# A change to a kernel

A Trainium2 kernel in Tile. Each change is traced through the code before it is run; then its result is given, and at the end why.

## The inputs

The reference program's inputs, by name, type and shape:

~~~text
x: float32 [16, 48, 48, 96]
L0_conv_in_proj_w: float32 [384, 96]
L0_conv_conv_w: float32 [3, 3, 1, 192]
L0_conv_conv_b: float32 [192]
L0_conv_x_proj_w: float32 [4, 38, 192]
L0_conv_dt_proj_w: float32 [4, 192, 6]
L0_conv_dt_proj_b: float32 [4, 192]
L0_conv_A_log: float32 [4, 192, 16]
L0_conv_Ds: float32 [4, 192]
L0_conv_out_proj_w: float32 [96, 192]
L0_conv_e1_w: float32 [384, 192]
L0_conv_e1_b: float32 [384]
L0_conv_bn1_g: float32 [384]
L0_conv_bn1_b: float32 [384]
L0_conv_bn1_m: float32 [384]
L0_conv_bn1_v: float32 [384]
L0_conv_e2_w: float32 [3, 3, 1, 384]
L0_conv_e2_b: float32 [384]
L0_conv_bn2_g: float32 [384]
L0_conv_bn2_b: float32 [384]
L0_conv_bn2_m: float32 [384]
L0_conv_bn2_v: float32 [384]
L0_conv_e3_w: float32 [96, 384]
L0_conv_e3_b: float32 [96]
L0_conv_se1_w: float32 [48, 96]
L0_conv_se1_b: float32 [48]
L0_conv_se2_w: float32 [96, 48]
L0_conv_se2_b: float32 [96]
L0_ffn_W1: float32 [384, 96]
L0_ffn_b1: float32 [384]
L0_ffn_W2: float32 [96, 384]
L0_ffn_b2: float32 [96]
L1_conv_in_proj_w: float32 [384, 96]
L1_conv_conv_w: float32 [192, 1, 3, 3]
L1_conv_conv_b: float32 [192]
L1_conv_x_proj_w: float32 [4, 38, 192]
L1_conv_dt_proj_w: float32 [4, 192, 6]
L1_conv_dt_proj_b: float32 [4, 192]
L1_conv_A_logs: float32 [768, 16]
L1_conv_Ds: float32 [768]
L1_conv_out_norm_g: float32 [192]
L1_conv_out_norm_b: float32 [192]
L1_conv_out_proj_w: float32 [96, 192]
L1_ffn_W1: float32 [384, 96]
L1_ffn_b1: float32 [384]
L1_ffn_W2: float32 [96, 384]
L1_ffn_b2: float32 [96]
~~~

## The kernel

This version passes the check below. Parts that the changes do not touch are left out, as marked.

~~~python
# ... lines 1 to 5 stand in the diff
from concourse import mybir
from concourse._compat import with_exitstack
# ... lines 8 to 14 stand in the diff
AX = mybir.AxisListType
NB = 16
HW = 48
L = HW * HW
DM = 96
DI = 192
NS = 16
DR = 6
NT = L // 128
HID = 384
PW = HW + 2
SUB = 384
CH = 2 * SUB
NCH = L // CH
ND = 32
NG = 4
GROUPS = NS // NG
STEPS = 2 * NCH * 12 * GROUPS
SHARE = (1, 0, 0, 0)
_P = np.arange(128)
KK = np.stack([np.zeros(128, int), (_P >= 64).astype(int), np.ones(128, int)])
DD = np.stack([_P, np.where(_P < 64, 128 + _P, _P), np.where(_P < 64, _P, 64 + _P)])
DB = 128 + _P % 64
class Pack:
    def __init__(self):
        self.at, self.n, self.parts = {}, 0, []
    def add(self, name, a):
        a = np.asarray(a)
        a = a.reshape(a.shape[0], -1)
        self.at[name] = (self.n, a.shape[1], a.shape[0])
        self.n += a.shape[1]
        self.parts.append(a)
    def array(self):
        out = np.zeros((128, self.n), np.float32)
        for (at, width, rows), a in zip(self.at.values(), self.parts):
            out[:rows, at : at + width] = a
        return out
def pack_scan(pk, t, in_proj_w, conv_w, conv_b, x_proj_w, dt_proj_w, dt_proj_b, a_log, ds, out_w):
# ... lines 53 to 55 left out
    pk.add(t + "wza", wt[:, DI : DI + 128])
    pk.add(t + "wzb", wt[:, DI + 128 :])
    pk.add(t + "cw", np.concatenate([conv_w[:128], conv_w[DB]], 1))
    pk.add(t + "cb", np.stack([conv_b[:128], conv_b[DB]], 1))
    wbc = np.zeros((128, 3, 4, NS, 2), np.float32)
    wdt = np.zeros((128, 3, 4, DR), np.float32)
    dtw = np.zeros((4, DR, 2, 3, 128), np.float32)
    vec = np.zeros((128, 2, 3), np.float32)
    dsv = np.zeros((128, 2, 3), np.float32)
    al = np.zeros((ND, NG, 2, 3, 4, GROUPS), np.float32)
    for pair in range(2):
        for j in range(3):
            k = 2 * pair + KK[j]
            rows = x_proj_w[k, :, DD[j]]
            for kk in range(2):
                on = KK[j] == kk
                wdt[on, j, 2 * pair + kk] = rows[on, :DR]
                wbc[on, j, 2 * pair + kk, :, 0] = rows[on, DR : DR + NS]
                wbc[on, j, 2 * pair + kk, :, 1] = rows[on, DR + NS :]
                dtw[2 * pair + kk, :, pair, j, on] = dt_proj_w[k, DD[j]][on]
            vec[:, pair, j] = dt_proj_b[k, DD[j]]
            dsv[:, pair, j] = ds[k, DD[j]]
            rates = a_log[k, DD[j]].reshape(4, ND, GROUPS, NG)
            al[:, :, pair, j] = rates.transpose(1, 3, 0, 2)
    pk.add(t + "wbc", wbc)
    pk.add(t + "wdt", wdt)
    pk.add(t + "dtw", dtw.reshape(4 * DR, -1))
    pk.add(t + "dtb", vec)
    pk.add(t + "ds", dsv)
# ... lines 85 to 89 left out
def folds():
    f = np.zeros((ND, NG, 4, 4, ND), np.float32)
    for i in range(4):
        for d in range(ND):
            f[d, :, i, i, d] = 1.0
    return f.reshape(128, 4 * 128)
def sub(ap):
    return ap.rearrange("p (q f) -> p q f", f=SUB)
def img(ap, w=HW):
    return ap.rearrange("p (h w) -> p h w", w=w)
def swapped(ap):
    return ap.rearrange("p (w h) -> p h w", h=HW)
NQ = L // SUB
PQ = SUB // HW
TQ = SUB // 128
class Net:
    def __init__(self, ctx, tc, wpack, at, b2, ffw):
        self.tc, self.nc = tc, tc.nc
        nc = self.nc
        pool = lambda name, **kw: ctx.enter_context(tc.tile_pool(name=name, **kw))
        self.const = pool("const", bufs=1)
        self.dram = pool("dram", bufs=1, space=bass.MemoryType.DRAM)
        self.small = pool("small", bufs=2)
# ... lines 113 to 120 stand in the diff
        self.w = self.const.tile([128, wpack.shape[1]], F32, name="wpack_sb")
        self.at = at
        half = wpack.shape[1] // 2
        nc.sync.dma_start(self.w[:, :half], wpack[:, :half])
        nc.scalar.dma_start(self.w[:, half:], wpack[:, half:])
        self.ident = self.const.tile([128, 128], F32, name="ident")
        make_identity(nc, self.ident)
        self.ones = self.const.tile([128, 128], F32, name="ones")
        nc.vector.memset(self.ones, 1.0)
        self.eps = {}
        for e in (1e-6, 1e-5):
            self.eps[e] = self.const.tile([128, 1], F32, name=f"eps{len(self.eps)}")
            nc.vector.memset(self.eps[e], e)
        self.a, self.skip = {}, {}
        for t in ("l0", "l1"):
            a = self.const.tile([128, 2 * 12 * GROUPS], F32, name=t + "_a")
            nc.scalar.activation(a, self.get(t + "al"), AF.Exp)
# ... lines 138 to 140 left out
            dv = self.get(t + "ds")
# ... lines 142 to 146 left out
        for t, bias in (("bn1", "e1b"), ("bn2", "e2b")):
            s = self.const.tile([128, 3], F32, name=t + "_s")
            nc.scalar.activation(s, self.get(t + "v"), AF.Sqrt, bias=self.eps[1e-5])
            nc.vector.reciprocal(s, s)
            nc.vector.tensor_tensor(s, s, self.get(t + "g"), ALU.mult)
            b = self.const.tile([128, 3], F32, name=t + "_b")
            nc.vector.tensor_tensor(b, self.get(bias), self.get(t + "m"), ALU.subtract)
            nc.vector.tensor_tensor(b, b, s, ALU.mult)
            nc.vector.tensor_tensor(b, b, self.get(t + "b"), ALU.add)
            self.bn[t] = (s, b)
        self.ow1 = {}
        for v, name in (("g", "ong"), ("b", "onb")):
            for i, half in enumerate("ab"):
                n = (128, 64)[i]
                o = self.const.tile([n, DM], F32, name=f"ow{half}{v}")
                nc.vector.tensor_scalar_mul(o, self.get("l1ow" + half), self.get(name)[:n, i : i + 1])
                self.ow1[v, half] = o
        self.ff = {}
        for i, t in enumerate(("l0", "l1")):
            st = self.bigt([128, HID + 3 * DM], "st")
            nc.sync.dma_start(st, ffw[:, i])
            w8 = self.const.tile([128, HID + 3 * DM], F8, name=t + "_w8")
            nc.vector.tensor_copy(w8, st, saturate=False)
            b8 = self.small.tile([128, 3], F8, name="b8")
            nc.vector.tensor_copy(b8, self.get(t + "b1"), saturate=False)
            b1 = self.const.tile([128, 3], F32, name=t + "_b1")
            nc.vector.tensor_copy(b1, b8)
            b2s = self.small.tile([128, DM], F32, name="b2s")
            nc.scalar.dma_start(b2s, b2[i : i + 1, :].broadcast_to([128, DM]))
            b28 = self.small.tile([128, DM], F8, name="b28")
            nc.vector.tensor_copy(b28, b2s, saturate=False)
            b2q = self.const.tile([128, DM], F16, name=t + "_b2")
            nc.vector.tensor_copy(b2q, b28)
            self.ff[t] = (w8, b1, b2q)
        self.taps = {}
        for name, w, at in (
# ... lines 183 to 189 left out
        ):
            dg = self.one.tile([128, 9, 128], F32, name="dg")
            for k in range(9):
                nc.vector.tensor_scalar_mul(dg[:, k, :], self.ident, self.get(w)[:, at + k : at + k + 1])
            d = self.dram.tile([128, 9 * 128], F32, name="taps_" + name)
            nc.sync.dma_start(d, dg.rearrange("p k m -> p (k m)"))
            self.taps[name] = d
        self.s = []
        for i in range(2):
            d = lambda name, shape: self.dram.tile(shape, F32, name=f"{name}_{i}")
            self.s.append(
                {
                    "x": d("x", [128, NT * DM]),
                    "xt": d("xt", [DM, L]),
                    "u": [d(f"u{j}", [128, L]) for j in range(3)],
                    "y": [d(f"y{j}", [128, L]) for j in range(3)],
                    "bc": d("bc", [4 * NS, NCH * 2 * CH]),
# ... lines 207 to 213 stand in the diff
    def bigt(self, shape, name, dt=F32):
# ... lines 215 to 252 stand in the diff
        p = self.bigt([128, PW * PW], name)
        nc.gpsimd.memset(p[:, : PW + 1], 0.0)
        sides = p[:, PW - 1 : PW - 1 + PW * (PW - 1)].rearrange("p (r w) -> p r w", w=PW)
        nc.gpsimd.memset(sides[:, :, 0:2], 0.0)
        nc.gpsimd.memset(p[:, PW * (PW - 1) :], 0.0)
# ... lines 258 to 268 stand in the diff
                nc.tensor.matmul(
                    img(o[:, :SUB]),
                    lhsT=dg[:, k, :],
                    rhs=img(p, PW)[:, PQ * q + i : PQ * q + i + PQ, j : j + HW],
# ... lines 273 to 315 stand in the diff
                    nc.scalar.activation(
                        swapped(u[2][64:])[:, PQ * q : PQ * q + PQ, :],
                        img(o[64:, :SUB]),
# ... lines 319 to 421 stand in the diff
                        lhsT=self.skip[t][:, j, :] if pair == 0 else self.ident,
                        rhs=first[:, q * SUB : (q + 1) * SUB],
# ... lines 424 to 491 stand in the diff
        s1, b1 = self.bn["bn1"]
# ... lines 493 to 546 stand in the diff
                for k, (y, w) in enumerate(terms):
                    nc.tensor.matmul(
                        o[:, i * DM : (i + 1) * DM],
                        lhsT=y[:, at : at + 128],
                        rhs=w,
# ... lines 552 to 557 stand in the diff
                nc.vector.tensor_tensor(xq, o[:, : TQ * DM], xq, ALU.add)
            else:
                for i in range(TQ):
                    at = TQ * q + i
                    nc.vector.scalar_tensor_tensor(
                        xq[:, i, :],
                        o[:, i * DM : (i + 1) * DM],
                        scale[:, at : at + 1],
                        xq[:, i, :],
# ... lines 567 to 589 stand in the diff
                nc.tensor.matmul(
                    o[:, i : i + 1],
                    lhsT=sq[:, i * 128 : (i + 1) * 128],
                    rhs=self.ones[: sq.shape[0], 0:1],
                    start=(k == 0),
# ... lines 595 to 602 stand in the diff
    def feed_forward(self, t, x):
        nc = self.nc
# ... lines 605 to 656 stand in the diff
        yield from self.before("l1", s, x)
    def final(self, i, out):
        nc, s = self.nc, self.s[i]
        ya, yb = yield from self.merge(s)
# ... lines 661 to 683 stand in the diff
    net = Net(ctx, tc, wpack, at, b2, ffw)
# ... lines 685 to 703 stand in the diff
        ("l0", i["L0_conv_conv_w"].reshape(9, DI).T, "A_log", "Ds"),
        ("l1", i["L1_conv_conv_w"].reshape(DI, 9), "A_logs", "Ds"),
    ):
        g = lambda n: i[f"L{t[1]}_conv_{n}"]
        pack_scan(
            pk,
            t,
            g("in_proj_w"),
            cw,
            g("conv_b"),
            g("x_proj_w"),
            g("dt_proj_w"),
            g("dt_proj_b"),
            g(al).reshape(4, DI, NS),
            g(ds).reshape(4, DI),
            g("out_proj_w"),
        )
        pk.add(t + "b1", cols(i[f"L{t[1]}_ffn_b1"]))
    g = lambda n: i[f"L0_conv_{n}"]
    for t in ("bn1", "bn2"):
        for v in "gbmv":
            pk.add(t + v, cols(g(f"{t}_{v}")))
    pk.add("e1b", cols(g("e1_b")))
    pk.add("e2b", cols(g("e2_b")))
    pk.add("e1a", g("e1_w").T[:128])
    pk.add("e1c", g("e1_w").T[128:])
    pk.add("e2w", g("e2_w").reshape(9, 3, 128).transpose(2, 1, 0))
    pk.add("e3w", g("e3_w").T.reshape(3, 128, DM).transpose(1, 0, 2))
# ... lines 732 to 740 left out
    for k in range(2):
        ffw[:DM, k, :HID] = i[f"L{k}_ffn_W1"].T
        ffw[:, k, HID:] = i[f"L{k}_ffn_W2"].T.reshape(3, 128, DM).transpose(1, 0, 2).reshape(128, 3 * DM)
    b2 = np.stack([i["L0_ffn_b2"], i["L1_ffn_b2"]])
    return pk, ffw, b2
def kernel(**inputs):
    import concourse.bacc as bacc
    from concourse.bass_utils import run_bass_kernel_spmd
    i = {k: np.asarray(v) for k, v in inputs.items()}
    pk, ffw, b2 = packed(i)
    x = np.ascontiguousarray(i["x"]).reshape(NB, L, DM)
    arrays = {
        "in_x_dram": x,
        "in_wpack_dram": pk.array(),
        "in_b2_dram": b2,
        "in_ffw_dram": ffw,
        "in_fold_dram": folds(),
    }
    nc = bacc.Bacc("TRN2", target_bir_lowering=False, num_devices=1)
    ap = {
        n: nc.dram_tensor(n, a.shape, mybir.dt.from_np(a.dtype), kind="ExternalInput").ap()
        for n, a in arrays.items()
    }
    out = nc.dram_tensor("out_0_dram", (NB, L, DM), F32, kind="ExternalOutput").ap()
    with tile.TileContext(nc) as tc:
        metaformer_kernel(
# ... lines 767 to 769 left out
            pk.at,
# ... lines 771 to 776 left out
    return r.results[0]["out_0_dram"].reshape(NB, HW, HW, DM)
~~~

## The check

Each version is built for the chip and then run in the instruction-level simulator with its race detector on. The run must end, and the outputs must be finite and agree with the reference within bounds. A version can fail by a data race, a semaphore race, a deadlock, NaN or inf, wrong values, a read of memory that it has not written, or a refusal by the build. The simulator fills memory that was never written with NaN and refuses most reads of bytes that still belong to an earlier tile. Tile gives a tile its slot at its first write; tiles of one tag take their slots in the order in which the code first writes them, while other ready work may be reordered; a deadlock over slots is found when the kernel is built.

## Change 1, to the kernel above

~~~diff
--- before.py
+++ after.py
@@ -1,5 +1,7 @@
+import collections
+import inspect
+import itertools
 from contextlib import ExitStack
-import ml_dtypes
 import numpy as np
 import concourse.bass as bass
 import concourse.tile as tile
@@ -8,7 +10,6 @@
 from concourse.masks import make_identity
 F32 = mybir.dt.float32
 F16 = mybir.dt.float16
-BF16 = mybir.dt.bfloat16
 F8 = mybir.dt.float8e5
 AF = mybir.ActivationFunctionType
 ALU = mybir.AluOpType
@@ -113,8 +114,7 @@
         self.sw = pool("sw", bufs=2)
         self.ps = pool("ps", bufs=2, space=bass.MemoryType.PSUM)
         self.psy = pool("psy", bufs=1, space=bass.MemoryType.PSUM)
-        self.xp = pool("xp", bufs=1)
-        self.big = pool("big", bufs=5)
+        self.big = pool("big", bufs=6)
         self.one = pool("one", bufs=1)
         self.work = pool("work", bufs=2)
         self.pq = pool("pq", bufs=2, space=bass.MemoryType.PSUM)
@@ -207,7 +207,6 @@
                     "dd": {(p, j): d(f"dd{p}{j}", [128, NCH * 2 * CH]) for p in range(2) for j in range(3)},
                 }
             )
-        self.turn = 0
     def get(self, name):
         at, width, rows = self.at[name]
         return self.w[:rows, at : at + width]
@@ -215,38 +214,81 @@
         return self.big.tile(shape, dt, name=name, tag="big")
     def pst(self, name="pst"):
         return self.pq.tile([128, 512], F32, name=name, tag="pq")
+    def piped(self, n, weight, *stages):
+        vals = [None] * n
+        for t in range(n + len(stages) - 1):
+            for k in reversed(range(len(stages))):
+                q = t - k
+                if 0 <= q < n:
+                    r = stages[k](q, vals[q])
+                    if inspect.isgenerator(r):
+                        r = yield from r
+                    vals[q] = r
+            yield weight if t < n else 1
+    def columns(self, weight, put, *terms):
+        nc = self.nc
+        def product(q, _):
+            o = self.pst()
+            for k, (w, y) in enumerate(terms):
+                nc.tensor.matmul(
+                    o[: w.shape[1], :SUB],
+                    lhsT=w,
+                    rhs=y[:, q * SUB : (q + 1) * SUB],
+                    start=(k == 0),
+                    stop=(k == len(terms) - 1),
+                )
+            return o
+        yield from self.piped(NQ, weight, product, put)
     def norm(self, x, eps):
         nc = self.nc
+        third = NT // 3
+        wide = [128, third, DM]
         m = self.small.tile([128, NT], F32, name="m")
         nc.vector.tensor_reduce(m, x, AX.X, ALU.add)
         nc.vector.tensor_scalar_mul(m, m, 1.0 / DM)
+        yield 3
         xm = self.bigt([128, NT, DM], "xm")
-        nc.gpsimd.tensor_tensor(xm, x, m.unsqueeze(2).broadcast_to([128, NT, DM]), ALU.subtract)
-        yield 6
+        for i in range(3):
+            at = slice(i * third, (i + 1) * third)
+            nc.gpsimd.tensor_tensor(
+                xm[:, at], x[:, at], m[:, at].unsqueeze(2).broadcast_to(wide), ALU.subtract
+            )
+            yield 2
+        yield 3
         sq = self.bigt([128, NT, DM], "sq")
         nc.scalar.activation(sq, xm, AF.Square)
+        yield 4
         s = self.small.tile([128, NT], F32, name="s")
         nc.vector.tensor_reduce(s, sq, AX.X, ALU.add)
-        yield 2
+        yield 3
         nc.scalar.activation(s, s, AF.Sqrt, bias=self.eps[eps], scale=1.0 / DM)
+        yield 5
         r = self.small.tile([128, NT], F32, name="r")
         nc.vector.reciprocal(r, s)
-        nc.gpsimd.tensor_tensor(xm, xm, r.unsqueeze(2).broadcast_to([128, NT, DM]), ALU.mult)
-        yield 4
+        yield 3
+        for i in range(3):
+            at = slice(i * third, (i + 1) * third)
+            nc.gpsimd.tensor_tensor(
+                xm[:, at], xm[:, at], r[:, at].unsqueeze(2).broadcast_to(wide), ALU.mult
+            )
+            yield 2
+        yield 3
         return xm
     def channels_first(self, xn, dt, name):
         nc = self.nc
         xt = self.bigt([DM, L], name, dt)
-        for q in range(NQ):
+        def turned(q, _):
             p = self.pst()
             for i in range(TQ):
                 nc.tensor.transpose(p[:DM, i * 128 : (i + 1) * 128], xn[:, TQ * q + i, :], self.ident)
+            return p
+        def put(q, p):
             out = xt[:, q * SUB : (q + 1) * SUB]
             if dt == F32:
                 nc.scalar.copy(out, p[:DM, :SUB])
             else:
                 nc.vector.tensor_copy(out, p[:DM, :SUB], saturate=False)
-            yield 1
+        yield from self.piped(NQ, 1.5, turned, put)
         return xt
     def padded(self, name):
         nc = self.nc
@@ -258,11 +300,13 @@
         return p
     def inside(self, p, q):
         return img(p, PW)[:, 1 + PQ * q : 1 + PQ + PQ * q, 1 : 1 + HW]
-    def conv(self, p, name, done):
-        nc = self.nc
+    def diagonals(self, name):
         dg = self.one.tile([128, 9, 128], F32, name="dg")
-        nc.sync.dma_start(dg.rearrange("p k m -> p (k m)"), self.taps[name])
-        for q in range(NQ):
+        self.nc.sync.dma_start(dg.rearrange("p k m -> p (k m)"), self.taps[name])
+        return dg
+    def conv(self, p, dg, put):
+        nc = self.nc
+        def nine(q, _):
             o = self.pst()
             for k in range(9):
                 i, j = divmod(k, 3)
@@ -273,43 +317,41 @@
                     start=(k == 0),
                     stop=(k == 8),
                 )
-            yield 6
-            done(q, o)
-            yield 0.8
+                if k in (1, 3, 5):
+                    yield 1.5
+            return o
+        yield from self.piped(NQ, 2, nine, put)
     def before(self, t, s, x):
         nc = self.nc
         xn = yield from self.norm(x, 1e-6)
         xt = yield from self.channels_first(xn, F32, "xt")
-        nc.scalar.dma_start(s["xt"], xt)
+        nc.sync.dma_start(s["xt"], xt)
         u = [None] * 3
         cb = self.get(t + "cb")
         for name, half in (("wxa", "a"), ("wxb", "b")):
+            dg = self.diagonals(t + half)
             p = self.padded(name)
-            for q in range(NQ):
-                o = self.pst()
-                nc.tensor.matmul(
-                    o[:, :SUB], lhsT=self.get(t + name), rhs=xt[:, q * SUB : (q + 1) * SUB], start=True, stop=True
-                )
+            def pixels(q, o):
                 nc.scalar.copy(self.inside(p, q), img(o[:, :SUB]))
-                yield 0.7
+            yield from self.columns(1.5, pixels, (self.get(t + name), xt))
             if half == "a":
                 u[0] = self.bigt([128, L], "u0")
-                def done(q, o):
+                def put(q, o):
                     nc.scalar.activation(
                         u[0][:, q * SUB : (q + 1) * SUB], o[:, :SUB], AF.Identity, bias=cb[:, 0:1]
                     )
-                yield from self.conv(p, t + half, done)
+                yield from self.conv(p, dg, put)
                 nc.scalar.activation(u[0], u[0], AF.Silu)
-                yield 1
+                yield 5
                 u[1] = self.bigt([128, L], "u1")
                 nc.scalar.copy(swapped(u[1][64:]), img(u[0][64:]))
-                yield 1
+                yield 3
                 u[2] = self.bigt([128, L], "u2")
                 nc.scalar.copy(swapped(u[2][:64]), img(u[0][:64]))
-                nc.scalar.dma_start(s["u"][0], u[0])
-                yield 1
+                nc.sync.dma_start(s["u"][0], u[0])
+                yield 3
             else:
-                def done(q, o):
+                def put(q, o):
                     nc.scalar.activation(
                         u[1][:64, q * SUB : (q + 1) * SUB], o[:64, :SUB], AF.Identity, bias=cb[:64, 1:2]
                     )
@@ -319,103 +361,115 @@
                         AF.Identity,
                         bias=cb[64:, 1:2],
                     )
-                yield from self.conv(p, t + half, done)
+                yield from self.conv(p, dg, put)
                 nc.scalar.activation(u[1][:64], u[1][:64], AF.Silu)
                 nc.scalar.activation(u[2][64:], u[2][64:], AF.Silu)
-                yield 1
+                yield 7
                 for j in (1, 2):
-                    nc.scalar.dma_start(s["u"][j], u[j])
+                    nc.sync.dma_start(s["u"][j], u[j])
         wbc = self.get(t + "wbc").rearrange("p (j m) -> p j m", j=3)
         wdt = self.get(t + "wdt").rearrange("p (j m) -> p j m", j=3)
         dts = self.bigt([4 * DR, L], "dts")
-        for c in range(NCH):
-            row = self.work.tile([128, CH], F32, name="row", tag="w3")
-            for q in range(2):
-                cs = slice(c * CH + q * SUB, c * CH + (q + 1) * SUB)
-                for w, m in ((wdt, 4 * DR), (wbc, 128)):
-                    o = self.pst()
-                    for j in range(3):
-                        nc.tensor.matmul(
-                            o[:m, :SUB], lhsT=w[:, j, :], rhs=u[j][:, cs], start=(j == 0), stop=(j == 2)
-                        )
-                    out = dts[:, cs] if m < 128 else row[:, q * SUB : (q + 1) * SUB]
-                    nc.scalar.copy(out, o[:m, :SUB])
-                    yield 2
-            to = s["bc"].rearrange("r (c w f) -> r c w f", c=NCH, w=2)[:, c]
-            nc.scalar.dma_start(to, row)
+        def put(q, o):
+            nc.scalar.copy(dts[:, q * SUB : (q + 1) * SUB], o[: 4 * DR, :SUB])
+        yield from self.columns(2, put, *((wdt[:, j, :], u[j]) for j in range(3)))
+        rows = {}
+        def put(q, o):
+            c, half = divmod(q, 2)
+            if half == 0:
+                rows[c] = self.work.tile([128, CH], F32, name="row", tag="w3")
+            nc.scalar.copy(rows[c][:, half * SUB : (half + 1) * SUB], o[:, :SUB])
+            if half == 1:
+                to = s["bc"].rearrange("r (c w f) -> r c w f", c=NCH, w=2)[:, c]
+                nc.sync.dma_start(to, rows[c])
+        yield from self.columns(2, put, *((wbc[:, j, :], u[j]) for j in range(3)))
         dtw = self.get(t + "dtw").rearrange("p (a m) -> p a m", m=128)
+        def inputs(pair, j, dl):
+            to = s["dd"][pair, j].rearrange("p (c w f) -> p c w f", c=NCH, w=2)
+            nc.sync.dma_start(to[:, :, 0, :], dl.rearrange("p (c f) -> p c f", c=NCH))
+            for c in range(NCH):
+                du = self.work.tile([128, CH], F32, name="du", tag="w3")
+                cs = slice(c * CH, (c + 1) * CH)
+                nc.gpsimd.tensor_tensor(du, dl[:, cs], u[j][:, cs], ALU.mult)
+                nc.sync.dma_start(to[:, c, 1, :], du)
+                yield 2
+        done = None
         for pair in range(2):
             for j in range(3):
                 col = 3 * pair + j
                 dl = self.bigt([128, L], "dl")
-                for q in range(NQ):
-                    o = self.pst()
-                    cs = slice(q * SUB, (q + 1) * SUB)
-                    nc.tensor.matmul(o[:, :SUB], lhsT=dtw[:, col, :], rhs=dts[:, cs], start=True, stop=True)
+                def put(q, o):
                     nc.scalar.activation(
-                        dl[:, cs], o[:, :SUB], AF.Identity, bias=self.get(t + "dtb")[:, col : col + 1]
+                        dl[:, q * SUB : (q + 1) * SUB],
+                        o[:, :SUB],
+                        AF.Identity,
+                        bias=self.get(t + "dtb")[:, col : col + 1],
                     )
-                    yield 0.7
+                yield from self.columns(1.5, put, (dtw[:, col, :], dts))
                 nc.scalar.activation(dl, dl, AF.Softplus)
-                to = s["dd"][pair, j].rearrange("p (c w f) -> p c w f", c=NCH, w=2)
-                nc.scalar.dma_start(to[:, :, 0, :], dl.rearrange("p (c f) -> p c f", c=NCH))
-                yield 1
-                for c in range(NCH):
-                    du = self.work.tile([128, CH], F32, name="du", tag="w3")
-                    cs = slice(c * CH, (c + 1) * CH)
-                    nc.gpsimd.tensor_tensor(du, dl[:, cs], u[j][:, cs], ALU.mult)
-                    nc.sync.dma_start(to[:, c, 1, :], du)
-                    yield 1.9
-    def scan(self, t, s):
-        nc = self.nc
-        rates = self.a[t].rearrange("p (a b i g) -> p a b i g", a=2, b=3, i=4)
+                yield 5
+                if done:
+                    yield from inputs(*done)
+                done = pair, j, dl
+        yield from inputs(*done)
+    def scans(self, phases):
+        nc, tc = self.nc, self.tc
         steps = []
-        for pair in range(2):
-            for c in range(NCH) if pair == 0 else reversed(range(NCH)):
-                for j in range(3):
-                    for i in range(4):
-                        for g in range(GROUPS):
-                            steps.append((pair, c, j, i, g))
-        held = {}
-        def loaded(pair, c, j, i, g):
-            if g == 0:
-                d = self.sw.tile([128, 2, CH], F32, name="d", bufs=4)
-                rows = s["dd"][pair, j][32 * i : 32 * i + 32, c * 2 * CH : (c + 1) * 2 * CH]
-                nc.sync.dma_start(
-                    d.rearrange("p w f -> p (w f)"), rows.unsqueeze(1).broadcast_to([ND, NG, 2 * CH])
-                )
-                held["d"] = d
-            kk = KK[j][32 * i]
-            if (j, i) in ((0, 0), (1, 2)):
-                b = self.sw.tile([128, 2, CH], F32, name="bc", bufs=6)
-                at = (2 * pair + kk) * NS + g * NG
-                rows = s["bc"][at : at + NG, c * 2 * CH : (c + 1) * 2 * CH]
-                nc.sync.dma_start(
-                    b.rearrange("p w f -> p (w f)"), rows.unsqueeze(0).broadcast_to([ND, NG, 2 * CH])
-                )
-                held["bc", g] = b
-            return held["d"], held["bc", g]
-        def begun(pair, c, j, i, g):
-            d, bc = loaded(pair, c, j, i, g)
+        for f, (t, s, _, _) in enumerate(phases):
+            for pair in range(2):
+                for c in range(NCH) if pair == 0 else reversed(range(NCH)):
+                    for j in range(3):
+                        for i in range(4):
+                            for g in range(GROUPS):
+                                steps.append((f, t, s, pair, c, j, i, g))
+        rates = {t: a.rearrange("p (a b i g) -> p a b i g", a=2, b=3, i=4) for t, a in self.a.items()}
+        todo = [work for _, _, work, _ in phases]
+        total = [w for _, _, _, w in phases]
+        given = [0.0] * len(phases)
+        ds, bcs, firsts, cur, pys = {}, {}, {}, {}, {}
+        folds = collections.deque()
+        kept = {"carry": None, "before": None}
+        def ready(f):
+            assert f == 0 or todo[f - 1] is None, "what a scan reads is not written yet"
+        def load_d(tile):
+            f, t, s, pair, c, j, i, g = steps[tile * GROUPS]
+            ready(f)
+            d = self.sw.tile([128, 2, CH], F32, name="d", bufs=4)
+            rows = s["dd"][pair, j][32 * i : 32 * i + 32, c * 2 * CH : (c + 1) * 2 * CH]
+            nc.sync.dma_start(d.rearrange("p w f -> p (w f)"), rows.unsqueeze(1).broadcast_to([ND, NG, 2 * CH]))
+            ds[tile] = d
+        def load_bc(block, g):
+            f, t, s, pair, c, j, i, _ = steps[block * 6 * GROUPS]
+            ready(f)
+            b = self.sw.tile([128, 2, CH], F32, name="bc", bufs=6)
+            at = (2 * pair + KK[j][32 * i]) * NS + g * NG
+            rows = s["bc"][at : at + NG, c * 2 * CH : (c + 1) * 2 * CH]
+            nc.sync.dma_start(b.rearrange("p w f -> p (w f)"), rows.unsqueeze(0).broadcast_to([ND, NG, 2 * CH]))
+            bcs[block, g] = b
+        def load_first(group):
+            f, t, s, pair, c, j, i, g = steps[group * 4 * GROUPS]
+            ready(f)
+            firsts[group] = self.sw.tile([128, CH], F32, name="first", bufs=1)
+            nc.sync.dma_start(firsts[group], s["u" if pair == 0 else "y"][j][:, c * CH : (c + 1) * CH])
+        def of(n):
+            return ds[n // GROUPS], bcs[n // (6 * GROUPS), n % GROUPS]
+        def decays(n):
+            f, t, s, pair, c, j, i, g = steps[n]
             a = self.ps.tile([128, 2, 512], F32, name="a", tag="ps").rearrange("p q f -> p (q f)")[:, :CH]
-            nc.scalar.activation(a, d[:, 0, :], AF.Exp, scale=rates[:, pair, j, i, g : g + 1])
+            nc.scalar.activation(a, of(n)[0][:, 0, :], AF.Exp, scale=rates[t][:, pair, j, i, g : g + 1])
+            cur["a", n] = a
+        def added(n):
+            d, bc = of(n)
             b = self.sw.tile([128, CH], F32, name="b", bufs=4)
             nc.gpsimd.tensor_tensor(b, d[:, 1, :], bc[:, 0, :], ALU.mult)
-            return a, b, bc[:, 1, :]
-        ready = [begun(*steps[0])]
-        before = carry = py = None
-        for n, (pair, c, j, i, g) in enumerate(steps):
-            if n + 1 < len(steps):
-                ready.append(begun(*steps[n + 1]))
-            a, b, cc = ready.pop(0)
-            cs = slice(c * CH, (c + 1) * CH)
-            if (j, i, g) == (0, 0, 0):
-                before = carry if c != (0, NCH - 1)[pair] else None
-                carry = self.sw.tile([128, 12 * GROUPS], F32, name="carry")
+            cur["b", n] = b
+        def folded(n, hc):
+            f, t, s, pair, c, j, i, g = steps[n]
+            group = n // (4 * GROUPS)
             if (i, g) == (0, 0):
                 py = self.psy.tile([128, 2, 512], F32, name="py")
-                first = self.sw.tile([128, CH], F32, name="first", bufs=1)
-                nc.sync.dma_start(first, s["u" if pair == 0 else "y"][j][:, cs])
+                pys[group] = py
+                first = firsts.pop(group)
                 for q in range(2):
                     nc.tensor.matmul(
                         py[:, q, :SUB],
@@ -424,68 +478,120 @@
                         start=True,
                         stop=False,
                     )
-            way = (lambda ap: ap) if pair == 0 else (lambda ap: ap[:, ::-1])
-            last = CH - 1 if pair == 0 else 0
-            at = (4 * j + i) * GROUPS + g
-            start = 0.0 if before is None else before[:, at : at + 1]
-            here = SHARE[self.turn % len(SHARE)] == 0
-            self.turn += 1
-            h = a if here else self.sw.tile([128, CH], F32, name="h")
-            nc.vector.tensor_tensor_scan(way(h), way(a), way(b), start, ALU.mult, ALU.add)
-            hc = self.sw.tile([128, CH], F32, name="hc", bufs=4)
-            (nc.vector if here else nc.gpsimd).tensor_tensor(hc, h, cc, ALU.mult)
-            if c != (NCH - 1, 0)[pair]:
-                nc.scalar.copy(carry[:, at : at + 1], h[:, last : last + 1])
+                if (group + 1) * 4 * GROUPS < len(steps):
+                    load_first(group + 1)
+            py = pys[group]
+            end = (i, g) == (3, GROUPS - 1)
             for q in range(2):
                 nc.tensor.matmul(
                     py[:, q, :SUB],
                     lhsT=self.fold[:, i, :],
                     rhs=hc[:, q * SUB : (q + 1) * SUB],
                     start=False,
-                    stop=((i, g) == (3, GROUPS - 1)),
+                    stop=end,
                 )
-            if (i, g) == (3, GROUPS - 1):
+            if end:
                 yt = self.sw.tile([128, CH], F32, name="yt", bufs=1)
                 nc.scalar.copy(sub(yt), py[:, :, :SUB])
-                nc.scalar.dma_start(s["y"][j][:, cs], yt)
-            yield
+                nc.sync.dma_start(s["y"][j][:, c * CH : (c + 1) * CH], yt)
+        def step(n):
+            f, t, s, pair, c, j, i, g = steps[n]
+            if (j, i, g) == (0, 0, 0):
+                kept["before"] = kept["carry"] if c != (0, NCH - 1)[pair] else None
+                kept["carry"] = self.sw.tile([128, 12 * GROUPS], F32, name="carry")
+            way = (lambda ap: ap) if pair == 0 else (lambda ap: ap[:, ::-1])
+            last = CH - 1 if pair == 0 else 0
+            at = (4 * j + i) * GROUPS + g
+            start = 0.0 if kept["before"] is None else kept["before"][:, at : at + 1]
+            a, b, cc = cur.pop(("a", n)), cur.pop(("b", n)), of(n)[1][:, 1, :]
+            here = SHARE[n % len(SHARE)] == 0
+            h = a if here else self.sw.tile([128, CH], F32, name="h")
+            nc.vector.tensor_tensor_scan(way(h), way(a), way(b), start, ALU.mult, ALU.add)
+            carried = None
+            if c != (NCH - 1, 0)[pair]:
+                carried = nc.scalar.copy(kept["carry"][:, at : at + 1], h[:, last : last + 1])
+            hc = self.sw.tile([128, CH], F32, name="hc", bufs=4)
+            def product():
+                return (nc.vector if here else nc.gpsimd).tensor_tensor(hc, h, cc, ALU.mult)
+            if here:
+                p = product()
+                if carried is not None:
+                    tc.declare_no_dep(p.ins, carried.ins, reason="both read h")
+                product = None
+            folds.append((n + (1 if here else 2), n, hc))
+            return product
+        blocks, tiles = len(steps) // (6 * GROUPS), len(steps) // GROUPS
+        bc_at = collections.defaultdict(list)
+        for block in range(blocks):
+            for g, slot in enumerate((-16, -16, -3, -2)):
+                bc_at[block * 6 * GROUPS + slot if block else -16].append((block, g))
+        load_first(0)
+        for n in range(-4 * GROUPS, len(steps) + 3):
+            for block, g in bc_at.get(n, ()):
+                load_bc(block, g)
+            if n % GROUPS == 0 and 0 <= n // GROUPS + 3 < tiles:
+                load_d(n // GROUPS + 3)
+            product = step(n) if 0 <= n < len(steps) else None
+            if 0 <= n + 2 < len(steps):
+                decays(n + 2)
+            if 0 <= n + 3 < len(steps):
+                added(n + 3)
+            if product:
+                product()
+            while folds and folds[0][0] <= n:
+                _, m, hc = folds.popleft()
+                folded(m, hc)
+            if 0 <= n < len(steps):
+                f = n // STEPS
+                share = (n % STEPS + 1) / (AHEAD * STEPS)
+                while todo[f] is not None and (given[f] < total[f] * share or share >= 1):
+                    w = next(todo[f], None)
+                    if w is None:
+                        todo[f] = None
+                    else:
+                        given[f] += w
     def merge(self, s):
         nc = self.nc
         y = []
         for j in range(3):
             y.append(self.bigt([128, L], f"y{j}"))
             nc.sync.dma_start(y[j], s["y"][j])
-        nc.gpsimd.tensor_tensor(img(y[0][:64]), img(y[0][:64]), swapped(y[2][:64]), ALU.add)
-        yield 5.5
-        nc.gpsimd.tensor_tensor(img(y[0][64:]), img(y[0][64:]), swapped(y[1][64:]), ALU.add)
-        yield 5.5
         low = self.bigt([64, L], "low")
         nc.scalar.copy(img(low), swapped(y[2][64:]))
-        yield 1
-        nc.gpsimd.tensor_tensor(y[1][:64], y[1][:64], low, ALU.add)
-        yield 5.5
+        yield 4
+        third = HW // 3
+        for into, of in ((img(y[0][:64]), swapped(y[2][:64])), (img(y[0][64:]), swapped(y[1][64:]))):
+            for i in range(3):
+                at = slice(i * third, (i + 1) * third)
+                nc.gpsimd.tensor_tensor(into[:, at], into[:, at], of[:, at], ALU.add)
+                yield 2
+        for c in range(NCH):
+            cs = slice(c * CH, (c + 1) * CH)
+            nc.gpsimd.tensor_tensor(y[1][:64, cs], y[1][:64, cs], low[:, cs], ALU.add)
+            yield 2
+        yield 3
         return y[0], y[1][:64]
     def gate(self, t, s, ya, yb):
         nc = self.nc
         xt = self.bigt([DM, L], "xt")
         nc.sync.dma_start(xt, s["xt"])
+        yield 4
         z = []
         for name, n in (("wza", 128), ("wzb", 64)):
-            z.append(self.bigt([n, L], name))
-            for q in range(NQ):
-                cs = slice(q * SUB, (q + 1) * SUB)
-                o = self.pst()
-                nc.tensor.matmul(o[:n, :SUB], lhsT=self.get(t + name), rhs=xt[:, cs], start=True, stop=True)
-                nc.scalar.copy(z[-1][:, cs], o[:n, :SUB])
-                yield 0.7
+            zi = self.bigt([n, L], name)
+            z.append(zi)
+            def put(q, o):
+                nc.scalar.copy(zi[:, q * SUB : (q + 1) * SUB], o[:n, :SUB])
+            yield from self.columns(1.5, put, (self.get(t + name), xt))
         for zi in z:
             nc.scalar.activation(zi, zi, AF.Silu)
-        yield 1
+        yield 8
         for zi, y in zip(z, (ya, yb)):
             for c in range(NCH):
                 cs = slice(c * CH, (c + 1) * CH)
                 nc.gpsimd.tensor_tensor(y[:, cs], y[:, cs], zi[:, cs], ALU.mult)
-                yield 1.9
+                yield 2
+        yield 3
         return z
     def branch(self, ya, yb):
         nc = self.nc
@@ -493,54 +599,54 @@
         s2, b2 = self.bn["bn2"]
         t2 = self.bigt([DM, L], "t2")
         for m in range(3):
+            dg = self.diagonals(f"e{m}")
             p = self.padded("e1")
-            for q in range(NQ):
-                cs = slice(q * SUB, (q + 1) * SUB)
-                o = self.pst()
-                for i, (name, y) in enumerate((("e1a", ya), ("e1c", yb))):
-                    nc.tensor.matmul(
-                        o[:, :SUB],
-                        lhsT=self.get(name)[:, m * 128 : (m + 1) * 128],
-                        rhs=y[:, cs],
-                        start=(i == 0),
-                        stop=(i == 1),
-                    )
+            def pixels(q, o):
                 nc.scalar.activation(
                     self.inside(p, q), img(o[:, :SUB]), AF.Relu, bias=b1[:, m : m + 1], scale=s1[:, m : m + 1]
                 )
-                yield 1.4
-            def done(q, o):
+            ms = slice(m * 128, (m + 1) * 128)
+            yield from self.columns(2, pixels, (self.get("e1a")[:, ms], ya), (self.get("e1c")[:, ms], yb))
+            full = self.bigt([128, L], "tm")
+            def put(q, o):
+                nc.scalar.activation(
+                    full[:, q * SUB : (q + 1) * SUB],
+                    o[:, :SUB],
+                    AF.Relu,
+                    bias=b2[:, m : m + 1],
+                    scale=s2[:, m : m + 1],
+                )
+            yield from self.conv(p, dg, put)
+            def put(q, o):
                 cs = slice(q * SUB, (q + 1) * SUB)
-                tm = self.work.tile([128, SUB], F32, name="tm", tag="w1")
-                nc.scalar.activation(tm, o[:, :SUB], AF.Relu, bias=b2[:, m : m + 1], scale=s2[:, m : m + 1])
-                o = self.pst()
-                nc.tensor.matmul(
-                    o[:DM, :SUB], lhsT=self.get("e3w")[:, m * DM : (m + 1) * DM], rhs=tm, start=True, stop=True
-                )
                 if m == 0:
                     nc.scalar.activation(t2[:, cs], o[:DM, :SUB], AF.Identity, bias=self.get("e3b"))
                 else:
                     nc.vector.tensor_tensor(t2[:, cs], o[:DM, :SUB], t2[:, cs], ALU.add)
-            yield from self.conv(p, f"e{m}", done)
+            yield from self.columns(1.5, put, (self.get("e3w")[:, m * DM : (m + 1) * DM], full))
         mean = self.small.tile([DM, 1], F32, name="mean")
         nc.vector.tensor_reduce(mean, t2, AX.X, ALU.add)
         nc.vector.tensor_scalar_mul(mean, mean, 1.0 / L)
+        yield 4
         o = self.pst()
         nc.tensor.matmul(o[:48, :1], lhsT=self.get("se1w"), rhs=mean, start=True, stop=True)
+        yield 3
         s48 = self.small.tile([48, 1], F32, name="s48")
         nc.scalar.activation(s48, o[:48, :1], AF.Relu, bias=self.get("se1b"))
-        yield 2.4
+        yield 3
         o = self.pst()
         nc.tensor.matmul(o[:DM, :1], lhsT=self.get("se2w"), rhs=s48, start=True, stop=True)
+        yield 3
         s96 = self.small.tile([DM, 1], F32, name="s96")
         nc.scalar.activation(s96, o[:DM, :1], AF.Sigmoid, bias=self.get("se2b"))
+        yield 4
         dg = self.small.tile([DM, DM], F32, name="dg96")
         nc.vector.tensor_scalar_mul(dg, self.ident[:DM, :DM], s96)
-        yield 1
+        yield 3
         return t2, dg
     def add_out(self, x, terms, scale=None):
         nc = self.nc
-        for q in range(NQ):
+        def product(q, _):
             o = self.pst()
             for i in range(TQ):
                 at = (TQ * q + i) * 128
@@ -552,6 +658,10 @@
                         start=(k == 0),
                         stop=(k == len(terms) - 1),
                     )
+                if i < TQ - 1:
+                    yield len(terms) / 2
+            return o
+        def put(q, o):
             xq = x[:, TQ * q : TQ * (q + 1), :]
             if scale is None:
                 xq = xq.rearrange("p s c -> p (s c)")
@@ -567,23 +677,32 @@
                         ALU.mult,
                         ALU.add,
                     )
-            yield TQ * len(terms) / 2
+        yield from self.piped(NQ, len(terms) / 2, product, put)
     def centred(self, ya, yb):
         nc = self.nc
         both = (ya, yb)
         squares = [self.bigt([y.shape[0], L], "sq") for y in both]
-        for q in range(NQ):
+        def put(q, o):
             cs = slice(q * SUB, (q + 1) * SUB)
+            for y in both:
+                n = y.shape[0]
+                nc.vector.scalar_tensor_tensor(y[:, cs], o[:n, :SUB], -1.0 / DI, y[:, cs], ALU.mult, ALU.add)
+            return cs
+        def square(q, cs):
+            for y, sq in zip(both, squares):
+                nc.scalar.activation(sq[:, cs], y[:, cs], AF.Square)
+        def total(q, _):
             o = self.pst()
             for i, y in enumerate(both):
                 nc.tensor.matmul(
-                    o[:, :SUB], lhsT=self.ones[: y.shape[0], :], rhs=y[:, cs], start=(i == 0), stop=(i == 1)
+                    o[:, :SUB],
+                    lhsT=self.ones[: y.shape[0], :],
+                    rhs=y[:, q * SUB : (q + 1) * SUB],
+                    start=(i == 0),
+                    stop=(i == 1),
                 )
-            for y, sq in zip(both, squares):
-                n = y.shape[0]
-                nc.vector.scalar_tensor_tensor(y[:, cs], o[:n, :SUB], -1.0 / DI, y[:, cs], ALU.mult, ALU.add)
-                nc.scalar.activation(sq[:, cs], y[:, cs], AF.Square)
-            yield 2.4
+            return o
+        yield from self.piped(NQ, 2.5, total, put, square)
         o = self.pst()
         for i in range(NT):
             for k, sq in enumerate(squares):
@@ -595,8 +714,10 @@
                     stop=(k == 1),
                 )
             yield 0.8
+        yield 2
         r = self.small.tile([128, NT], F32, name="rt")
         nc.scalar.activation(r, o[:, :NT], AF.Sqrt, bias=self.eps[1e-5], scale=1.0 / DI)
+        yield 5
         nc.vector.reciprocal(r, r)
         yield 1
         return r
@@ -605,52 +726,69 @@
         w8, b1, b2 = self.ff[t]
         xn = yield from self.norm(x, 1e-5)
         xq = yield from self.channels_first(xn, F8, "xq")
-        for q in range(NQ):
-            h1 = self.work.tile([128, 3, SUB], F16, name="h1", tag="w3")
-            for m in range(3):
-                o = self.pst()
-                nc.tensor.matmul(
-                    o[:, :SUB],
-                    lhsT=w8[:DM, m * 128 : (m + 1) * 128],
-                    rhs=xq[:, q * SUB : (q + 1) * SUB],
-                    start=True,
-                    stop=True,
-                )
-                nc.scalar.copy(h1[:, m, :], o[:, :SUB])
-                yield 0.7
-                nc.vector.tensor_scalar(h1[:, m, :], h1[:, m, :], b1[:, m : m + 1], 0.0, ALU.add, ALU.max)
-            hq = self.work.tile([128, 3, SUB], F8, name="hq", tag="w1")
-            nc.vector.tensor_copy(hq, h1, saturate=False)
-            yield 0.7
+        hq = self.bigt([128, 3, L], "hq", F8)
+        h1 = {}
+        def hidden(n, _):
+            q, m = divmod(n, 3)
+            o = self.pst()
+            nc.tensor.matmul(
+                o[:, :SUB],
+                lhsT=w8[:DM, m * 128 : (m + 1) * 128],
+                rhs=xq[:, q * SUB : (q + 1) * SUB],
+                start=True,
+                stop=True,
+            )
+            return o
+        def rounded(n, o):
+            q, m = divmod(n, 3)
+            if m == 0:
+                h1[q] = self.work.tile([128, 3, SUB], F16, name="h1", tag="w3")
+            nc.scalar.copy(h1[q][:, m, :], o[:, :SUB])
+        def relu(n, _):
+            q, m = divmod(n, 3)
+            h = h1[q][:, m, :]
+            nc.vector.tensor_scalar(h, h, b1[:, m : m + 1], 0.0, ALU.add, ALU.max)
+            if m == 2:
+                nc.vector.tensor_copy(hq[:, :, q * SUB : (q + 1) * SUB], h1[q], saturate=False)
+        yield from self.piped(3 * NQ, 1.5, hidden, rounded, relu)
+        def product(q, _):
             o = self.pst()
             for i in range(TQ):
+                at = (TQ * q + i) * 128
                 for m in range(3):
                     nc.tensor.matmul(
                         o[:, i * DM : (i + 1) * DM],
-                        lhsT=hq[:, m, i * 128 : (i + 1) * 128],
+                        lhsT=hq[:, m, at : at + 128],
                         rhs=w8[:, HID + m * DM : HID + (m + 1) * DM],
                         start=(m == 0),
                         stop=(m == 2),
                     )
+            return o
+        def half(q, o):
             y1 = self.work.tile([128, TQ, DM], F16, name="y1")
             nc.scalar.copy(y1.rearrange("p s c -> p (s c)"), o[:, : TQ * DM])
-            yield 0.5
+            return y1
+        def add(q, y1):
             nc.gpsimd.tensor_tensor(y1, y1, b2.unsqueeze(1).broadcast_to([128, TQ, DM]), ALU.add)
             xs = x[:, TQ * q : TQ * (q + 1), :]
             nc.gpsimd.tensor_tensor(xs, xs, y1, ALU.add)
-            yield 1.5
+        yield from self.piped(NQ, 2, product, half, add)
+        yield 2
     def tokens(self, src):
-        x = self.xp.tile([128, NT, DM], F32, name="xs")
+        x = self.bigt([128, NT, DM], "xs")
         self.nc.sync.dma_start(x, src)
         return x
     def first(self, i, src):
-        yield from self.before("l0", self.s[i], self.tokens(src))
+        x = self.tokens(src)
+        yield 4
+        yield from self.before("l0", self.s[i], x)
     def middle(self, i, src):
         nc, s = self.nc, self.s[i]
         ya, yb = yield from self.merge(s)
         yield from self.gate("l0", s, ya, yb)
         t2, dg = yield from self.branch(ya, yb)
         x = self.tokens(src)
+        yield 4
         yield from self.add_out(x, [(ya, self.get("l0owa")), (yb, self.get("l0owb")), (t2, dg)])
         yield from self.feed_forward("l0", x)
         nc.sync.dma_start(s["x"], x.rearrange("p s c -> p (s c)"))
@@ -661,23 +799,13 @@
         r = yield from self.centred(ya, yb)
         za, zb = yield from self.gate("l1", s, ya, yb)
         x = self.tokens(s["x"].rearrange("p (s c) -> p s c", c=DM))
+        yield 4
         yield from self.add_out(x, [(ya, self.ow1["g", "a"]), (yb, self.ow1["g", "b"])], r)
         yield from self.add_out(x, [(za, self.ow1["b", "a"]), (zb, self.ow1["b", "b"])])
         yield from self.feed_forward("l1", x)
         nc.sync.dma_start(out, x)
-WORK = {"first": 201, "middle": 464, "final": 151}
-AHEAD = 0.94
-def together(scan, others):
-    total = sum(WORK[name] for name, _ in others)
-    def all_others():
-        for _, gen in others:
-            yield from gen
-    other, done = all_others(), 0
-    for n, _ in enumerate(scan):
-        while done < total * (n + 1) / (AHEAD * STEPS):
-            done += next(other, 1e9)
-    for _ in other:
-        pass
+WORK = {"first": 320, "middle": 720, "final": 244}
+AHEAD = 268 / 288
 @with_exitstack
 def metaformer_kernel(ctx: ExitStack, tc: tile.TileContext, x, wpack, at, b2, ffw, fold, out):
     nc = tc.nc
@@ -685,19 +813,24 @@
     net.fold = net.const.tile([128, 4, 128], F32, name="fold_sb")
     nc.scalar.dma_start(net.fold.rearrange("p a b -> p (a b)"), fold)
     image = lambda ap, m: ap[m].rearrange("(s p) c -> p s c", p=128)
-    first = lambda m: ("first", net.first(m % 2, image(x, m)))
-    middle = lambda m: ("middle", net.middle(m % 2, image(x, m)))
-    final = lambda m: ("final", net.final(m % 2, image(out, m)))
-    scan = lambda t, m: net.scan(t, net.s[m % 2])
-    for _ in first(0)[1]:
-        pass
+    first = lambda m: (net.first(m % 2, image(x, m)), WORK["first"])
+    middle = lambda m: (net.middle(m % 2, image(x, m)), WORK["middle"])
+    final = lambda m: (net.final(m % 2, image(out, m)), WORK["final"])
+    phases = []
+    def phase(t, m, *work):
+        gens = [g for g, _ in work]
+        phases.append((t, net.s[m % 2], itertools.chain(*gens), sum(w for _, w in work)))
     for m in range(0, NB, 2):
-        together(scan("l0", m), [final(m - 1), first(m + 1)] if m else [first(m + 1)])
-        together(scan("l0", m + 1), [middle(m)])
-        together(scan("l1", m), [middle(m + 1)])
-        together(scan("l1", m + 1), [final(m), first(m + 2)] if m + 2 < NB else [final(m)])
-    for _ in final(NB - 1)[1]:
-        pass
+        phase("l0", m, *([final(m - 1)] if m else []), first(m + 1))
+        phase("l0", m + 1, middle(m))
+        phase("l1", m, middle(m + 1))
+        phase("l1", m + 1, final(m), *([first(m + 2)] if m + 2 < NB else []))
+    with tc.manual_schedule():
+        for _ in first(0)[0]:
+            pass
+        net.scans(phases)
+        for _ in final(NB - 1)[0]:
+            pass
 def packed(i):
     pk = Pack()
     for t, cw, al, ds in (
~~~

### Trace

1. The hunks, in order.
 - Imports: `collections`, `inspect` and `itertools` come in; `ml_dtypes` and `BF16` go.
 - Pools: `xp` is dropped, and `big` goes from 5 to 6 slots.
 - `self.turn` is dropped.
 - `piped` and `columns` are new; `norm` has its GpSimd work split into thirds; `channels_first` and `conv` are staged over tag `pq` (2 PSUM banks).
 - `before`: staged products, `dl` multiplied one trip late, DMAs moved to the sync queue.
 - `scan` becomes `scans`: one loop over all phases, with lookahead on `d`, `bc`, `first`, `a`, `b`, `hc`, and a `declare_no_dep`.
 - `merge`, `gate`, `branch`, `add_out`, `centred`, `feed_forward`: staged; `hq` and `tm` move to tag `big`; `xs` too.
 - Driver: `phases` inside `tc.manual_schedule()`.

2. Names and space. No printed line after the change uses `BF16`, `ml_dtypes` or `self.turn`. The left-out lines cannot be judged. `big` gains about 10000 bytes (50·50·4, from `padded`). `xp` returns 18·96·4 = 6912, and tag `w1` (2·1536 = 3072) has no printed user left. Growth is about 16 bytes before padding, so no sum is needed. PSUM is `ps` 4 banks, `psy` 2, `pq` 2, making 8 as before.

3. `piped` with two stages: trip 0 runs product(0); trip 1 runs put(0), then product(1). Does a third `pq` tile get written before the first is read? At trip 2, put(1) precedes product(2), whose slot belonged to q=0, read at trip 1. `put` running one trip behind `product`, with two slots, closes it. `centred` has three stages, but only `put` reads the bank. The closures named `put` each finish under their own `yield from`, so rebinding the name later is harmless.

4. `big` slots. In `before`, `u0,u1,u2,dts` stay live. `dl` of the current trip and the one in `done` make six. The next `dl` comes only after `yield from inputs(*done)`, so the previous one's last reader is already written. Earlier, `xt`, `wxb`, `u0..u2` make five. `branch` holds `ya,yb,t2,e1,tm`, five. In `gate` `ya,yb,xt` and two z tiles make five. `feed_forward` holds `x,xm,xq,hq`, with `sq` dead. No seventh live tile was found.

5. `hq` is F8 `[128, 3, L]`, 6912 bytes, and fits the slot. `relu` writes the q-slice at m=2, and `product` starts after all 20 trips, so every byte is written. `h1` for q=1 appears at t=4 in `rounded`, after relu(2) of q=0 in the same trip. `y1` is read by `add` one trip after `half`, with two slots.

6. Constants: `NCH` = 3, `GROUPS` = 4, `STEPS` = 2·3·12·4 = 288. `d`: tile 0 loads at n=-12, tile 3 at n=0, tile 4 at n=4. Tile 4 takes tile 0's slot, whose last readers are added(3) at n=0 and decays(3) at n=1. Both precede the load. Tile 4 is first read by added(16) at n=13.

7. `bc`, six slots. Block 0 loads four at n=-16; block 1 g0 and g1 load at n=8, filling the six. Block 1 g2 at n=21 takes block 0 g0, last read by the product of step 20. That step has `SHARE[0]` = 1, so its product is on GpSimd, emitted at the end of n=20. g3 at n=22 takes g1, last read at step 21. added(26) at n=23 and added(27) at n=24 follow their loads. Block 2 at n=32 takes g2 and g3 of block 0, done at 22 and 23. No slot cycle forms.

8. `a` has two slots. decays(n+2) at n takes the slot of a(n). For n%4 ≠ 0 the product is emitted inside `step(n)` ahead of it. For n%4 = 0 only the scan reads `a`. `b` (4 slots): added(n+3) takes b(n-1), already scanned. `hc` (4): folded at n+1 or n+2, before hc(n+4).

9. Does a fold run before its `first`, or twice over one `py`? `load_first(0)` precedes the loop, and each later one follows the matmuls that read the single slot. For pair 1, group 9 reads `y[0]` at c=2, loaded while group 8 begins. Group 6 wrote it earlier. The final trips to `len(steps)+3` empty `folds`.

10. Phase edges. `share` reaches 1 at n%288 = 267, or 268 if rounding falls short. The work is then drained and `todo[f]` set to None. The next phase's first load is `bc` at 288-16 = 272; `d` is at 276, and `first` comes with folded(272). `ready(f)` holds. At n=288 folded(287) is due and emitted before the work loop starts `merge`, so `s["y"]` is complete in traced order. `first(m+2)` writes buffers of parity 0 only after `l1` of m has ended.

11. The carry. For n%4 ≠ 0, `h = a`, which is PSUM. `carried = nc.scalar.copy(...)` reads column 767 or 0, and the Vector `product()` reads all 768 columns. `tc.declare_no_dep(p.ins, carried.ins, reason="both read h")` removes the edge. Is data at risk? Both only read `h`, both follow the scan, and `carry` and `hc` are distinct outputs. The slot's next write, decays(n+2), follows both accessors.

12. The banks are still shared. The Trainium skill's PSUM page says a ScalarE read and a VectorE read of one bank and quadrant at once raise a collision on the chip. Column 767 lies in the second bank and the product walks the first 512 columns before it, so for pair 0 a prompt copy can miss the overlap. For pair 1, column 0 shares the first bank, and `hc` is not reversed, so the product begins there. Nothing printed orders these reads. On silicon this is a real hazard. Whether the check counts two reads as a conflict is not shown; as bytes, no write is involved.

13. Other operands: GpSimd touches only SBUF (`xm`, `du`, `y`, `b`). `merge` copies `low` first, then adds in thirds of 16 rows; row slices of `img` and `swapped` agree. `columns` takes `w.shape[1]` of 24, 64, 96 or 128, matching each put.

14. Weighing: slots, lookahead, phase edges and shapes all close. The one open point is step 12, a read beside a read in one bank, the riskiest new access. As a data race it is closed by both being reads and by decays(n+2) following both. A detector that applies the bank rule to reads would report it as B. The forecast is a pass, with that as the main doubt.

Verdict before the run: it passes the check (chance of passing: 60 in 100).

### Result

The version failed with a data race.

~~~text
PsumBankConflict: PSUM bank conflict (core 0): Activation READ(a_803) and the earlier DVE READ(a_803) both use PSUM bank 3, partitions 0-31, and nothing orders them: the earlier instruction is DVE instruction #107 and engine Activation is only synchronized with DVE instructions through #106.
Prior Instruction I-824 : DVE TensorTensor wait:S[DVE_49]>=106 out=[dt.float32@hc_823_set:[[768, 128], [1, 768]]] in=[dt.float32@a_803_set:[[1024, 128], [1, 768]], dt.float32@bc_785_set+768:[[1536, 128], [1, 768]]] op=AluOpType.mult  update:S[DVE_49]++1
Current Instruction I-822 : ACT TensorCopy wait:S[DVE_49]>=106 out=[dt.float32@carry_809_set+1:[[48, 128], [1, 1]]] in=[dt.float32@a_803_set+767:[[1024, 128], [1, 1]]]  update:S[Activation_49]++1
~~~

## Trying a fix

Step 12 found this: `declare_no_dep` removes the order between I-824, DVE #107 reading `a_803`, and I-822, the carry copy of column 767, waiting only for #106, in bank 3. The repair restores that edge; SBUF `h` products never had the call, and no other printed line has it.

~~~diff
--- before.py
+++ after.py
@@ -515,7 +515,5 @@
                 return (nc.vector if here else nc.gpsimd).tensor_tensor(hc, h, cc, ALU.mult)
             if here:
-                p = product()
-                if carried is not None:
-                    tc.declare_no_dep(p.ins, carried.ins, reason="both read h")
+                product()
                 product = None
             folds.append((n + (1 if here else 2), n, hc))
~~~

Without the declaration Tile sees two engines on one PSUM bank and orders the product after the earlier carry copy, as it ordered the same pair, in the other order, before the change. The copy waits only for the scan, so no cycle arises. No tile or byte is added. The remaining risk is a second fault behind the first, in the left-out lines, the slots of `big` or the phase edges, since the run stopped early in the scans. Chance of passing: 85 in 100.

The patched version passed the check.

The run bears out that the removed edge was the fault and that no second one stood behind it for this check; the patched version was not run on a chip. The patch cures the fault. It gives up the overlap of the carry copy with the Vector product, which now waits for the copy; writing the copy after `product()`, as the kernel above does, would put the edge the other way. `carried` is left assigned but unread.

## Why change 1 failed

Two engines that read one PSUM bank and quadrant need an order between them, reads against reads included. The message applies that rule, and the Trainium skill's PSUM page counts the pair as a collision that raises an error and mostly returns wrong data. Before the change, Tile's own same-bank edge protected these lines. A chip would be harmed whenever the two reads touch one bank at the same time; not run.

The trace in hindsight. Step 12 found the pair and the rule, and wrote "Nothing printed orders these reads"; step 14 then closed it "by both being reads". The doubt was whether the check counts two reads, though the cited page includes reads against reads. Step 11's question "Is data at risk?" was the wrong test: the bank is the resource, and the deleted edge was the only order between the two reads. The page's rule and the deleted edge made a failure the better forecast before the run.

Step 12's remark that a prompt copy "can miss the overlap" for pair 0 is timing, not order, and the reported copy is of that pair.

Step 8 says that for n%4 = 0 "only the scan reads `a`". That holds, because `h` is then an SBUF tile, but it also means that the shared bank arises for n%4 ≠ 0 only, three steps in four, and of those only where the carry copy is made.

To carry over. When a change removes a dependency between ScalarE and VectorE instructions because both only read, check whether the tile is in PSUM: two unordered reads of one bank and quadrant are a conflict there, by the skill's PSUM page and by this checker.
